# A change to a kernel

A Trainium2 kernel in raw Bass. Each change is traced through the code before it is run; then its result is given, and at the end why.

## The inputs

From the reference program:

~~~python
kernel_name = 'mk_xattn_ffn_d1_seqx_r4_8d5bec'
~~~

The reference program's inputs, by name, type and shape:

~~~text
x: float32 [64, 128, 256]
ctx_768: float32 [64, 128, 192]
L0_xattn_Wq: float32 [256, 1024]
L0_xattn_Wk: float32 [192, 1024]
L0_xattn_Wv: float32 [192, 1024]
L0_xattn_Wo: float32 [1024, 256]
L0_xattn_bo: float32 [256]
L0_xattn_q_down: float32 [256, 32]
L0_xattn_q_up: float32 [32, 1024]
L0_xattn_q_alpha: float32 [1]
L0_xattn_k_down: float32 [192, 32]
L0_xattn_k_up: float32 [32, 1024]
L0_xattn_k_alpha: float32 [1]
L0_xattn_v_down: float32 [192, 32]
L0_xattn_v_up: float32 [32, 1024]
L0_xattn_v_alpha: float32 [1]
L0_xattn_o_down: float32 [1024, 32]
L0_xattn_o_up: float32 [32, 256]
L0_xattn_o_alpha: float32 [1]
L0_xattn_Wk_ipa: float32 [192, 1024]
L0_xattn_Wv_ipa: float32 [192, 1024]
L0_ffn_w1: float32 [1024, 256]
L0_ffn_conv_w: float32 [1024, 1, 3]
L0_ffn_conv_b: float32 [1024]
L0_ffn_w2: float32 [256, 1024]
~~~

## The kernel

This version passes the check below. Parts that the changes do not touch are left out, as marked.

~~~python
from contextlib import ExitStack
import concourse.bass as bass
from concourse import mybir
F32 = mybir.dt.float32
F32R = mybir.dt.float32r
BF16 = mybir.dt.bfloat16
ALU = mybir.AluOpType
ACT = mybir.ActivationFunctionType
AX = mybir.AxisListType
P = 128
SEQS, TOK, DM = 64, 128, 256
CD = 192
HEADS, DH = 16, 64
ID = HEADS * DH
RANK = 32
IPA = 4
ORG = TOK - IPA
HID = 1024
NB = 4
GROUPS = SEQS // NB
T = NB * TOK
PAIRS = HEADS // 2
QUADS = HEADS // 4
CHUNKS = QUADS * NB
HALVES = 2 * CHUNKS
CT = HID // P
LN_EPS = 1e-5
CLIP = 1e-5
MAGIC = 12582912.0
UNITS = 2 + 6 * QUADS
U_Q, U_K, U_V = (0, 3), (1, 4), (2, 5)
# ... lines 32 to 40 stand in the diff
M_QT, M_BC1 = 12, 13
M_F1 = 14
M_TILE = (0, 1, 3, 4, 6, 7, 9, 10)
M_HMAX = M_F1 + M_TILE[-1] + 4
# ... lines 45 to 47 left out
Q2_DVE = len(range(0, CT, 3))
FINISH_HALVES = M_F2[1] + 2
class At:
    def __init__(self, off, reg=None, lo=None, hi=None):
        self.off, self.reg = off, reg
        self.lo, self.hi = (off, off) if reg is None else (lo, hi)
    def shift(self, k):
        return At(self.off + k, self.reg, self.lo + k, self.hi + k)
    def exists(self, first=0):
        return self.lo >= first and self.hi < GROUPS
    def count(self, per, k):
        return per * self.off + k if self.reg is None else self.reg * per + (per * self.off + k)
# ... lines 60 to 65 left out
def need(eng, sem, value):
    if isinstance(value, int) and value <= 0:
        return
    eng.wait_ge(sem, value)
# ... lines 70 to 79 left out
def program(nc, x, ctxT, cipaT, Wq, Wk, Wv, Wo, bo, q_downT, q_up, k_downT, k_up, v_downT, v_up, o_downT, o_up,
            alphas, Wk_ipa, Wv_ipa, w1T, conv_w, conv_b, w2T, out):
    with ExitStack() as ctx:
        def sb(name, shape, dt=F32):
            return ctx.enter_context(nc.sbuf_tensor(name, shape, dt))
        def sem(name):
            return ctx.enter_context(nc.semaphore(name))
        WQ = [sb(f"WQ{i}", [P, 2, ID], F32R) for i in "hl"]
# ... lines 88 to 92 left out
        W1 = sb("W1", [P, 2, HID], BF16)
        W2 = sb("W2", [P, CT, DM], BF16)
        BO = sb("BO", [P, DM])
        CW = sb("CW", [P, CT, 3])
        CB = sb("CB", [P, CT])
        WD = sb("WD", [P, 2])
        IDF = sb("IDF", [P, P])
        IDB = sb("IDB", [P, P], BF16)
        ONES = sb("ONES", [P, P])
# ... lines 102 to 109 left out
        QM = sb("QM", [P, PAIRS, 2, T])
# ... lines 111 to 119 left out
        X2 = sb("X2", [P, NB, DM])
        Q1T = sb("Q1T", [P, 2, T], BF16)
        BC = sb("BC", [P, T])
        GBS = sb("GBS", [P, 4, NB, TOK])
        GB = [GBS[:, i] for i in range(4)]
        H = sb("H", [P, CT, T])
        BS = [sb(f"BS{i}", [P, NB, 6]) for i in range(2)]
# ... lines 127 to 133 left out
        SMALL = sb("SMALL", [P, 8])
# ... lines 135 to 140 left out
        PS = ctx.enter_context(nc.psum_tensor("PS", [P, 8, 512], F32))
# ... lines 142 to 146 left out
        psF = PS[:, 7, :]
        consts, factors_zero, ident = sem("consts"), sem("factors_zero"), sem("ident")
        small_in = sem("small_in")
        w_in = [sem(f"w_in{i}") for i in range(5)]
        du_full, du_used = sem("du_full"), sem("du_used")
        wsum, wsum_all, wscale = sem("wsum"), sem("wsum_all"), sem("wscale")
        w_high, w_low = sem("w_high"), sem("w_low")
        wq_steps = sem("wq_steps")
        kv_full, kv_used, ipa_out = sem("kv_full"), sem("kv_used"), sem("ipa_out")
        zeroed = sem("zeroed")
# ... lines 157 to 162 left out
        c_split = sem("c_split")
# ... lines 164 to 181 left out
        f2_full, fin_done = sem("f2_full"), sem("fin_done")
        out_done = sem("out_done")
        vipa_dram = nc.dram_tensor("v_ipa_rows", [SEQS * IPA, ID], F32, kind="Internal").ap()
        kipa_dram = nc.dram_tensor("k_ipa_columns", [GROUPS, P, PAIRS * NB * IPA], F32, kind="Internal").ap()
# ... lines 186 to 205 stand in the diff
                du.append((q_dn_t, k, q_up_t, c, wq_raw[:, k, 512 * c:512 * c + 512], 0))
        for k, (a, b) in enumerate(((wk_raw, wv_raw), (wkr_raw, wvr_raw))):
            for c in range(2):
                du.append((k_dn_t, k, k_up_t, c, a[:, 512 * c:512 * c + 512], 1))
                du.append((v_dn_t, k, v_up_t, c, b[:, 512 * c:512 * c + 512], 2))
        DU_O = len(du)
        DU_N = DU_O + 4
        splits = [(wq_raw[:, k, :], WQ[0][:, k, :], WQ[1][:, k, :], DH ** -0.5) for k in range(2)]
        splits += [(wk_raw, WK[0][:], WK[1][:], 1.0), (wv_raw, WV[0][:], WV[1][:], 1.0),
                   (wkr_raw, WKR[0][:], WKR[1][:], 1.0), (wvr_raw, WVR[0][:], WVR[1][:], 1.0)]
        splits += [(wo_raw[:, 4 * k:4 * k + 4, :], WO[0][:, 4 * k:4 * k + 4, :], WO[1][:, 4 * k:4 * k + 4, :], 1.0) for k in range(2)]
        du_of_split = [2, 4, 7, 8, 11, 12, 14, 16]
# ... lines 218 to 249 stand in the diff
            def project(g, n):
                if n == 0:
                    need(sp, unit_full, g.count(UNITS, 2 - UNITS))
                    sp.dma_start(XIN[:], seqs(x, g)).then_inc(x_in, 16)
                    need(sp, c_split, g.count(2, 0))
                    i = g.off if g.reg is None else g.reg + g.off
                    sp.dma_start(CRAW[:], ctxT[i][0:P, :]).then_inc(c_in, 16)
                    sp.dma_start(RRAW[0:64, :], ctxT[i][P:CD, :]).then_inc(c_in, 16)
                    sp.dma_start(RRAW[64:128, :], ctxT[i][P:CD, :]).then_inc(c_in, 16)
                if n == N_KI:
                    need(sp, kipa_in, g.count(QUADS, 0))
                    i = g.off if g.reg is None else g.reg + g.off
                    sp.dma_start(KI[:].rearrange("p k n -> p (k n)"), kipa_dram[i]).then_inc(ki_in, 16)
                q = quad_at(n - N_K[0])
                if q is not None:
                    need(sp, o_full, g.count(CHUNKS, 4 * q + NB - CHUNKS))
                    rows_of = vipa_dram.rearrange("(g b j) n -> g j b n", b=NB, j=IPA)
                    i = g.off if g.reg is None else g.reg + g.off
                    sp.dma_start(V[ORG:TOK, :, 256 * q:256 * q + 256],
                                 rows_of[i][:, :, 256 * q:256 * q + 256]).then_inc(vipa_in[q], 16)
            def attend(g, n):
                if n == 12 and g.exists():
                    need(sp, x2_done, g.count(2, 0))
                    sp.dma_start(XRES[:], seqs(x, g)).then_inc(xres_in, 16)
            def finish(g, n):
# ... lines 275 to 281 stand in the diff
                if g.exists():
                    project(g, n + HALVES)
                if g.shift(1).exists(1):
                    project(g.shift(1), n)
                if g.shift(-2).exists():
                    finish(g.shift(-2), n + HALVES)
                if g.shift(-1).exists():
                    finish(g.shift(-1), n)
            run_groups(sp, steps)
            sp.wait_ge(out_done, 16 * GROUPS)
# ... lines 292 to 322 stand in the diff
            def project(g, n):
                if n == N_XT:
                    pe.wait_ge(ln1_done, g.count(1, 1))
                    for k in range(2):
                        bank = unit(g, k)
                        for b in range(NB):
                            m = pe.transpose(bank[:, TOK * b:TOK * b + TOK], XIN[:, b, P * k:P * k + P], IDF[:])
                        m.then_inc(unit_full, 1)
                for a in range(2):
                    q = quad_at(n - N_Q[a])
                    if q is not None:
# ... lines 334 to 336 left out
                        bank = unit(g, 2 + 6 * q + U_Q[a])
# ... lines 338 to 342 left out
                    if q is not None:
                        tile = slice(P * (2 * q + a), P * (2 * q + a) + P)
                        pe.wait_ge(c_split, g.count(2, 2))
                        bank = unit(g, 2 + 6 * q + U_K[a])
# ... lines 347 to 351 left out
                    if q is not None:
                        bank = unit(g, 2 + 6 * q + U_V[a])
# ... lines 354 to 411 left out
            def finish(g, n):
                if n == M_QT:
                    pe.wait_ge(q1_done, g.count(1, 1))
                    need(pe, fin_done, g.count(2, 0))
                    bank = psF.bitcast(BF16).rearrange("p (k b t) -> p k b t", k=2, b=NB)
# ... lines 417 to 420 left out
                if n == M_BC1:
                    pe.wait_ge(diag_done, g.count(2, 1))
                    pe.wait_ge(q1t_done, g.count(1, 1))
                    mm(psF, ONES[:], DIAG.rearrange("p b t -> p (b t)"), start=True, stop=True).then_inc(bc_full, 1)
                j = tile_at(n - M_F1)
                if 0 <= j < CT:
                    if j == 0:
                        pe.wait_ge(bc_done, g.count(2, 1))
                    else:
                        pe.wait_ge(g_done, g.count(CT, j))
# ... lines 431 to 438 left out
                if n == M_BC2:
                    pe.wait_ge(diag_done, g.count(2, 2))
                    mm(psF, ONES[:], DIAG.rearrange("p b t -> p (b t)"), start=True, stop=True).then_inc(bc_full, 1)
                for c in range(2):
                    if n == M_F2[c]:
                        if c == 0:
                            pe.wait_ge(q2_done, g.count(CT, CT))
                        else:
                            pe.wait_ge(fin_done, g.count(2, 1))
                        for b in range(2):
                            tok = slice(TOK * (2 * c + b), TOK * (2 * c + b) + TOK)
# ... lines 450 to 467 stand in the diff
                    project(g.shift(1), n)
                if g.shift(-2).exists():
                    finish(g.shift(-2), n + HALVES)
                if g.shift(-1).exists():
                    finish(g.shift(-1), n)
# ... lines 473 to 489 stand in the diff
                    need(act, unit_full, g.count(UNITS, 0))
                    act.activation(CTH[0][:], CRAW[:], ACT.Identity)
                    act.activation(CTR[:], RRAW[:], ACT.Identity).then_inc(c_high, 1)
                if n == N_XT:
                    for k in range(2):
                        act.wait_ge(unit_full, g.count(UNITS, k + 1))
                        act.activation(XT[0][:, k, :], psU[k], ACT.Identity).then_inc(xt_high, 1)
                for a in range(2):
                    q = quad_at(n - N_Q[a] - 1)
                    if q is not None:
                        u = 2 + 6 * q + U_Q[a]
                        act.wait_ge(unit_full, g.count(UNITS, u + 1))
                        act.activation(QM[0:64, 2 * q + a, 0, :], psU[u % 2][0:64, :], ACT.Identity)
                        act.activation(QM[64:128, 2 * q + a, 1, :], psU[u % 2][64:128, :], ACT.Identity).then_inc(unit_free[u % 2], 1)
                    q = quad_at(n - N_K[a] - 1)
                    if q is not None:
                        u = 2 + 6 * q + U_K[a]
                        act.wait_ge(unit_full, g.count(UNITS, u + 1))
                        act.activation(KT[:, 2 * q + a, :, 0:ORG], psU[u % 2].rearrange("p (b t) -> p b t", b=NB)[:, :, 0:ORG],
                                       ACT.Identity).then_inc(unit_free[u % 2], 1)
                q = quad_at(n - N_V[1] - 1)
                if q is not None:
                    u = 2 + 6 * q + U_V[1]
                    act.wait_ge(unit_full, g.count(UNITS, u + 1))
                    act.activation(V[0:ORG, 2:4, 256 * q:256 * q + 256],
                                   psU[u % 2][0:ORG, :].rearrange("p (b n) -> p b n", b=2), ACT.Identity).then_inc(unit_free[u % 2], 1)
            def attend(g, n, half_of):
                s = n // 2
                gc, c = chunk_at(g, s - 2)
                if half_of == "pt" and gc.exists():
                    act.wait_ge(t_full, gc.count(CHUNKS, c + 1))
                    act.activation(PT[:], psT, ACT.Identity).then_inc(pt_done, 1)
                gc, c = chunk_at(g, s - 3)
                if half_of == "ot" and gc.exists():
                    act.wait_ge(o_full, gc.count(CHUNKS, c + 1))
                    act.activation(OT[0][c % 2][:], psO, ACT.Identity).then_inc(ot_high, 1)
# ... lines 526 to 531 left out
            def finish(g, n):
                if n == M_QT + 1:
                    act.wait_ge(q1t_full, g.count(1, 1))
                    act.activation(Q1T[:].rearrange("p k t -> p (k t)"), psF.bitcast(BF16), ACT.Identity).then_inc(q1t_done, 1)
                for c, m in enumerate((M_BC1 + 1, M_BC2 + 1)):
                    if n == m:
# ... lines 538 to 540 left out
                        else:
                            act.wait_ge(g_done, g.count(CT, CT))
                        act.activation(BC[:], psF, ACT.Identity).then_inc(bc_done, 1)
                j = tile_at(n - M_F1 - 1)
                if 0 <= j < CT:
                    act.wait_ge(g_done, g.count(CT, j + 1))
                    if j < NB:
                        need(act, out_done, g.count(16, 0))
                    act.activation(H[:, j, :].rearrange("p (b t) -> p b t", b=NB), GB[j % 4], ACT.Identity,
                                   bias=CB[:, j:j + 1], scale=CW[:, j, 1:2]).then_inc(t1_done, 1)
                j = tile_at(n - M_F1 - 3)
                if 0 <= j < CT:
# ... lines 553 to 561 stand in the diff
                if n % 2 == 0:
                    attend(g, n, "pt")
                    attend(g, n, "ot")
                if g.exists():
                    project(g, n + HALVES)
                if g.shift(1).exists(1):
                    project(g.shift(1), n)
                if g.shift(-2).exists():
                    finish(g.shift(-2), n + HALVES)
                if g.shift(-1).exists():
                    finish(g.shift(-1), n)
                if n % 2 == 0:
                    attend(g, n, "exp")
# ... lines 575 to 634 stand in the diff
                for b in range(NB):
                    m = dve.bn_aggr(MV[i][:, b, :], BS[i][:, b, :])
                m.then_inc(mv_sem, 1)
                dve.wait_ge(mv_sem, g.count(1, 1))
                dve.tensor_scalar(VE[i][:], MV[i][:, :, 1], LN_EPS, None, ALU.add).then_inc(var_sem, 1)
            def normalise(i, dst, src):
                for b in range(NB):
                    m = dve.tensor_scalar(dst[:, b, :], src[:, b, :], MV[i][:, b, 0:1], RS[i][:, b:b + 1],
                                          ALU.subtract, ALU.mult)
                return m
            def scales(g, i, clip, levels, worth):
                step = lambda k: dve.wait_ge(quant[i], g.count(4, k))
# ... lines 647 to 650 left out
                dve.reciprocal(AR[i][:], AM[i][:]).then_inc(quant[i], 1)
                step(3)
                dve.tensor_scalar(AS[i][:], AR[i][:], levels, None, ALU.mult).then_inc(quant[i], 1)
# ... lines 654 to 657 left out
            def project(g, n):
                if n in (N_STATS, N_STATS + 1):
                    if n == N_STATS:
                        dve.wait_ge(x_in, g.count(16, 16))
                    for b in range(2 * (n - N_STATS), 2 * (n - N_STATS) + 2):
                        m = dve.bn_stats(BS[0][:, b, :], XIN[:, b, :])
                    if n == N_STATS + 1:
                        m.then_inc(ln1_stats, 1)
                if n == N_VAR:
                    variance(g, 0, ln1_stats, ln1_mv, ln1_var)
                if n == N_NORM:
                    dve.wait_ge(ln1_rstd, g.count(1, 1))
                    normalise(0, XIN, XIN).then_inc(ln1_done, 1)
                if n == N_CSPLIT:
                    dve.wait_ge(c_high, g.count(1, 1))
                    dve.tensor_tensor(CTR[64:128, :], RRAW[64:128, :], CTR[64:128, :].bitcast(F32), ALU.subtract).then_inc(c_split, 1)
                if n == N_XT + 1:
                    for k in range(2):
                        dve.wait_ge(xt_high, g.count(2, k + 1))
                        dve.tensor_tensor(XT[1][:, k, :], psU[k], XT[0][:, k, :].bitcast(F32), ALU.subtract).then_inc(unit_free[k], 1)
                q = quad_at(n - N_V[0] - 1)
                if q is not None:
                    u = 2 + 6 * q + U_V[0]
                    dve.wait_ge(unit_full, g.count(UNITS, u + 1))
                    dve.tensor_copy(V[0:ORG, 0:2, 256 * q:256 * q + 256],
                                    psU[u % 2][0:ORG, :].rearrange("p (b n) -> p b n", b=2)).then_inc(unit_free[u % 2], 1)
            def attend_low(g, s):
                gc, c = chunk_at(g, s - 3)
                if gc.exists():
                    dve.wait_ge(ot_high, gc.count(CHUNKS, c + 1))
                    dve.tensor_tensor(OT[1][c % 2][:], psO, OT[0][c % 2][:].bitcast(F32), ALU.subtract).then_inc(ot_done, 1)
            def attend(g, s):
                gc, c = chunk_at(g, s - 1)
                if g.exists():
                    dve.wait_ge(s_full, g.count(CHUNKS, s + 1))
                    dve.tensor_reduce(MX[s % 2][:, 4:8], psS[:, :, ORG:TOK], AX.X, ALU.max, negate=True).then_inc(max_done, 1)
                    dve.tensor_reduce(MX[s % 2][:, 0:4], psS[:, :, 0:ORG], AX.X, ALU.max, negate=True)
                if gc.exists():
                    dve.wait_ge(exp_done, gc.count(CHUNKS, c + 1))
                    dve.tensor_reduce(SU[c % 2][:, 4:8], SM[c % 2][:, :, ORG:TOK], AX.X, ALU.add).then_inc(sum_done, 1)
                if g.exists():
                    dve.wait_ge(max_done, g.count(CHUNKS, s + 1))
                    dve.tensor_tensor(SM[s % 2][:, :, ORG:TOK], psS[:, :, ORG:TOK],
                                      MX[s % 2][:, 4:8].unsqueeze(2).broadcast_to([P, 4, IPA]), ALU.add).then_inc(sub_done, 1)
                if gc.exists():
                    dve.wait_ge(sum_done, gc.count(CHUNKS, c + 1))
                    dve.reciprocal(RC[c % 2][:], SU[c % 2][:]).then_inc(rec_done, 1)
            def finish(g, n):
# ... lines 706 to 712 left out
                for c in range(2):
                    if n == M_X2[c]:
# ... lines 715 to 717 left out
                        dve.tensor_tensor(X2[:, 2 * c:2 * c + 2, :], psY[c], XRES[:, 2 * c:2 * c + 2, :], ALU.add).then_inc(x2_done, 1)
# ... lines 719 to 724 left out
                if n == M_NORM:
                    dve.wait_ge(ln2_rstd, g.count(1, 1))
                    normalise(1, XN2, X2).then_inc(ln2_done, 1)
                    dve.wait_ge(ln2_done, g.count(1, 1))
                    dve.tensor_reduce(AR[0][:], XN2, AX.X, ALU.max, apply_absolute_value=True).then_inc(quant[0], 1)
                if n == M_NORM + 1:
# ... lines 731 to 736 left out
                    dve.tensor_scalar(Q1, XN2, MAGIC, None, ALU.subtract).then_inc(q1_done, 1)
                j = tile_at(n - M_F1 - 2)
                if 0 <= j < CT:
                    dve.wait_ge(t2_done, g.count(CT, j + 1))
                    y = H[:, j, :].rearrange("p (b t) -> p b t", b=NB)
                    dve.scalar_tensor_tensor(out=y[:, :, 0:TOK - 1], in0=GB[j % 4][:, :, 1:TOK], scalar=CW[:, j, 2:3],
                                              in1=y[:, :, 0:TOK - 1], op0=ALU.mult, op1=ALU.add).then_inc(t3_done, 1)
                j = tile_at(n - M_F1 - 1)
                if 0 <= j < CT:
                    dve.wait_ge(t1_done, g.count(CT, j + 1))
                    y = H[:, j, :].rearrange("p (b t) -> p b t", b=NB)
                    dve.scalar_tensor_tensor(out=y[:, :, 1:TOK], in0=GB[j % 4][:, :, 0:TOK - 1], scalar=CW[:, j, 0:1],
                                             in1=y[:, :, 1:TOK], op0=ALU.mult, op1=ALU.add).then_inc(t2_done, 1)
                j = tile_at(n - M_F1)
                if 0 <= j < CT:
                    dve.wait_ge(f1_full, g.count(CT, j + 1))
                    if j == 0:
                        dve.wait_ge(bc_done, g.count(2, 1))
                    if j >= 4:
                        dve.wait_ge(h_done, g.count(CT, j - 3))
                    dve.tensor_tensor(GB[j % 4].rearrange("p b t -> p (b t)"), psF, BC[:], ALU.mult).then_inc(g_done, 1)
                j = tile_at(n - M_F1 - 3)
                if 0 <= j < CT:
                    dve.wait_ge(th_done, g.count(CT, j + 1))
                    y = H[:, j, :].rearrange("p (b t) -> p b t", b=NB)
                    dve.scalar_tensor_tensor(out=y, in0=GB[j % 4], scalar=1.0, in1=y, op0=ALU.add, op1=ALU.mult).then_inc(h_done, 1)
                if n in (M_HMAX, M_HMAX + 1):
                    if n == M_HMAX:
                        dve.wait_ge(h_done, g.count(CT, CT))
                    for b in range(2 * (n - M_HMAX), 2 * (n - M_HMAX) + 2):
                        dve.tensor_reduce(HM[:, b, :], H[:, :, TOK * b:TOK * b + TOK].rearrange("p j t -> p t j"), AX.X, ALU.max,
                                          apply_absolute_value=True).then_inc(hm_done, 1)
                if n == M_HT:
                    dve.wait_ge(ht_full, g.count(1, 1))
                    dve.tensor_reduce(AR[1][:], psF.rearrange("p (b c) -> p b c", b=NB), AX.X, ALU.max).then_inc(quant[1], 1)
                    scales(g, 1, 2 * CLIP, 127.0, 1.0 / 254.0)
                for j in range(0, CT, 3):
                    if n == M_Q2 + j // 3:
                        dve.wait_ge(bc_done, g.count(2, 2))
                        if j >= 4:
                            dve.wait_ge(q2_done, g.count(CT, j - 3))
                        dve.tensor_tensor(GB[j % 4].rearrange("p b t -> p (b t)"), H[:, j, :], BC[:], ALU.mult).then_inc(q2_scaled[0], 1)
                for j in range(CT):
                    if n == M_Q2 + j // 3:
                        if j % 3 == 0:
                            dve.wait_ge(q2_scaled[0], g.count(Q2_DVE, j // 3 + 1))
                        else:
# ... lines 784 to 795 stand in the diff
                    project(g, n + HALVES)
                if g.shift(1).exists(1):
                    project(g.shift(1), n)
                if g.shift(-1).exists():
                    finish(g.shift(-1), n)
# ... lines 801 to 806 stand in the diff
                               pattern=[[-1, P]], channel_multiplier=1).then_inc(ident, 1)
            pool.wait_ge(ident, 2)
            pool.tensor_copy(IDB[:], IDF[:]).then_inc(ident, 1)
            pool.wait_ge(consts, 1)
            def carrier(g, i):
                if g.reg is not None:
                    pool.tensor_tensor(IDLE[1][:, i:i + 1], HALF[:, 0:1], HALF[:, 0:1], ALU.add)
            def project(g, n):
                if n == N_POW:
                    pool.wait_ge(ln1_var, g.count(1, 1))
                    pool.tensor_tensor(RS[0][:], VE[0][:], HALF[:], ALU.pow).then_inc(ln1_rstd, 1)
                if n == N_CSPLIT:
                    pool.wait_ge(c_high, g.count(1, 1))
                    pool.tensor_tensor(CTH[1][:], CRAW[:], CTH[0][:].bitcast(F32), ALU.subtract).then_inc(c_split, 1)
                q = quad_at(n - N_V[0])
                if q is not None:
                    pool.wait_ge(ki_in, g.count(16, 16))
                    need(pool, s_full, g.count(CHUNKS, 4 * q + NB - CHUNKS))
                    carrier(g, q)
                    for a in range(2 * q, 2 * q + 2):
                        m = pool.tensor_copy(KT[:, a, :, ORG:TOK], KI[:, a, :].rearrange("p (b j) -> p b j", b=NB))
                    m.then_inc(kipa_in, 1)
            def attend(g, n):
                s, half = divmod(n, 2)
                gc, c = chunk_at(g, s - 1)
                if half == 0 and gc.exists():
                    pool.wait_ge(rec_done, gc.count(CHUNKS, c + 1))
                    for i, part in enumerate((SM[c % 2][:, :, 0:ORG], SM[c % 2][:, :, ORG:TOK])):
                        shape = [P, 4, (ORG, IPA)[i]]
                        m = pool.tensor_tensor(part, part, RC[c % 2][:, 4 * i:4 * i + 4].unsqueeze(2).broadcast_to(shape), ALU.mult)
                    m.then_inc(p_done, 1)
            def finish(g, n):
                if n == M_POW:
                    pool.wait_ge(ln2_var, g.count(1, 1))
                    pool.tensor_tensor(RS[1][:], VE[1][:], HALF[:], ALU.pow).then_inc(ln2_rstd, 1)
                for j in range(CT):
                    if n == M_Q2 + j // 3 and j % 3:
                        pool.wait_ge(bc_done, g.count(2, 2))
# ... lines 845 to 855 stand in the diff
                    b = (n - 16) // 2
                    pool.wait_ge(xres_in, g.count(16, 16))
                    pool.tensor_tensor(XRES[:, b, :], XRES[:, b, :], BO[:], ALU.add).then_inc(xres_done, 1)
            def steps(g, n):
                if g.exists():
                    project(g, n + HALVES)
                if g.shift(-2).exists():
                    finish(g.shift(-2), n + HALVES)
# ... lines 864 to 898 left out
~~~

## The check

Each version is built for the chip and then run in the instruction-level simulator with its race detector on. The run must end, and the outputs must be finite and agree with the reference within bounds. A version can fail by a data race, a semaphore race, a deadlock, NaN or inf, wrong values, a read of memory that it has not written, or a refusal by the build. The simulator fills memory that was never written with NaN and refuses most reads of bytes that still belong to an earlier tile.

## Change 1, to the kernel above

~~~diff
--- before.py
+++ after.py
@@ -32,9 +32,12 @@
 N_STATS, N_VAR, N_POW, N_NORM = 0, 2, 3, 5
 N_XT = 8
 N_CSPLIT = 8
-N_KI = 6
+N_KI = 10
 N_Q, N_K, N_V = (10, 14), (11, 15), (13, 16)
 N_QUAD = (0, 8, 16, 23)
+TERNARY = 5
+TERNARY_SUM = TERNARY + 4
+EARLY_HALVES = N_XT + 2
 M_X2 = (5, 7)
 M_STATS = 7
 M_POW, M_NORM = 9, 10
@@ -186,20 +189,20 @@
         qm_flat = QM[:].rearrange("p a b t -> p (a b t)")
         wq_raw = qm_flat[:, 0:2048].rearrange("p (k n) -> p k n", k=2)
         wk_raw, wkr_raw, wv_raw, wvr_raw = (qm_flat[:, 2048 + 1024 * i:3072 + 1024 * i] for i in range(4))
-        w1_raw = qm_flat[:, 6144:8192]
+        q_up_t, k_up_t = (qm_flat[:, 6144 + 1024 * i:7168 + 1024 * i] for i in range(2))
         kt_flat = KT[:].rearrange("p a b t -> p (a b t)")
-        w2_raw = kt_flat[:, 0:2048]
+        v_up_t, o_dn_t = (kt_flat[:, 2048 + 1024 * i:3072 + 1024 * i] for i in range(2))
+        x2_flat = X2[:].rearrange("p b d -> p (b d)")
+        q_dn_t, k_dn_t, v_dn_t, o_up_t = (x2_flat[:, 256 * i:256 * i + 256] for i in range(4))
+        wo_raw = GBS[:].rearrange("p i b t -> p (i b t)").rearrange("p (k n) -> p k n", k=PAIRS)
         v_flat = V[:].rearrange("p b n -> p (b n)")
         wki_raw, wkir_raw, wvi_raw, wvir_raw = (v_flat[:, 1024 * i:1024 * i + 1024] for i in range(4))
-        h_flat = H[:].rearrange("p a t -> p (a t)")
-        wo_raw = GBS[:].rearrange("p i b t -> p (i b t)").rearrange("p (k n) -> p k n", k=PAIRS)
-        ki_all = h_flat[:, 0:2048].rearrange("p (g k n) -> p g k n", g=GROUPS, k=PAIRS)
-        q_up_t, k_up_t, v_up_t, o_dn_t = (h_flat[:, 1024 * i:1024 * i + 1024] for i in range(4))
-        x2_flat = X2[:].rearrange("p b d -> p (b d)")
-        q_dn_t, k_dn_t, v_dn_t, o_up_t = (x2_flat[:, 256 * i:256 * i + 256] for i in range(4))
         ci_t = SM[0][:].rearrange("p a t -> p (a t)")[:, 0:256]
         cir_t = SM[1][:].rearrange("p a t -> p (a t)")[:, 0:256]
-        vi_t = kt_flat[:, 2048:4096].rearrange("p (a n) -> p a n", a=2)
+        h_flat = H[:].rearrange("p a t -> p (a t)")
+        ki_all = h_flat[:, 0:2048].rearrange("p (g k n) -> p g k n", g=GROUPS, k=PAIRS)
+        vi_t = h_flat[:, 2048:4096].rearrange("p (a n) -> p a n", a=2)
+        w1_raw, w2_raw = h_flat[:, 0:2048], h_flat[:, 2048:4096]
         du = []
         for k in range(2):
             for c in range(2):
@@ -218,32 +221,6 @@
         block = ctx.enter_context(nc.Block())
         @block.sync
         def _(sp):
-            def rows(t, r, src):
-                return sp.dma_start(t[0:r, :], src)
-            sp.wait_ge(factors_zero, 1)
-            for t, src in ((q_dn_t, q_downT), (k_dn_t[:, 0:CD], k_downT), (v_dn_t[:, 0:CD], v_downT),
-                           (k_dn_t[:, CD:256], k_downT[:, P:CD]), (v_dn_t[:, CD:256], v_downT[:, P:CD]),
-                           (q_up_t, q_up), (k_up_t, k_up), (v_up_t, v_up), (o_dn_t, o_downT), (o_up_t, o_up)):
-                rows(t, RANK, src).then_inc(small_in, 16)
-            sp.dma_start(SMALL[:, 0:4], alphas.broadcast_to([P, 4])).then_inc(small_in, 16)
-            sp.dma_start(BO[:], bo.broadcast_to([P, DM])).then_inc(small_in, 16)
-            sp.dma_start(CW[:], conv_w).then_inc(small_in, 16)
-            sp.dma_start(CB[:], conv_b).then_inc(small_in, 16)
-            sp.dma_start(wq_raw, Wq.rearrange("(k p) n -> p k n", p=P)).then_inc(w_in[0], 16)
-            for t, tr, src in ((wk_raw, wkr_raw, Wk), (wv_raw, wvr_raw, Wv)):
-                sp.dma_start(t, src[0:P, :]).then_inc(w_in[1], 16)
-                sp.dma_start(tr[0:64, :], src[P:CD, :]).then_inc(w_in[1], 16)
-                sp.dma_start(tr[64:128, :], src[P:CD, :]).then_inc(w_in[1], 16)
-            sp.dma_start(wo_raw, Wo.rearrange("(k p) n -> p k n", p=P)).then_inc(w_in[2], 16)
-            sp.dma_start(w1_raw.rearrange("p (k n) -> p k n", k=2), w1T.rearrange("(k p) n -> p k n", p=P)).then_inc(w_in[3], 16)
-            sp.dma_start(w2_raw.rearrange("p (k n) -> p k n", k=CT), w2T.rearrange("(k p) n -> p k n", p=P)).then_inc(w_in[3], 16)
-            for t, tr, src in ((wki_raw, wkir_raw, Wk_ipa), (wvi_raw, wvir_raw, Wv_ipa), (ci_t, cir_t, cipaT)):
-                sp.dma_start(t, src[0:P, :]).then_inc(w_in[4], 16)
-                sp.dma_start(tr[0:64, :], src[P:CD, :]).then_inc(w_in[4], 16)
-            sp.wait_ge(kv_used, 12)
-            sp.dma_start(kipa_dram.rearrange("g p (k n) -> p g k n", k=PAIRS), ki_all).then_inc(ipa_out, 16)
-            sp.dma_start(vipa_dram.rearrange("(a p) n -> p a n", p=P), vi_t).then_inc(ipa_out, 16)
-            sp.wait_ge(ipa_out, 32)
             def seqs(t, g):
                 v = t.rearrange("(g b) t d -> g t b d", b=NB)
                 return v[g.off if g.reg is None else g.reg + g.off]
@@ -275,7 +252,32 @@
                 if n == FINISH_HALVES - 1:
                     sp.wait_ge(fin_done, g.count(2, 2))
                     sp.dma_start(seqs(out, g), OUTT).then_inc(out_done, 16)
-            for n in range(HALVES):
+            for n in range(EARLY_HALVES):
+                project(At(0), n)
+            sp.dma_start(wq_raw, Wq.rearrange("(k p) n -> p k n", p=P)).then_inc(w_in[0], 16)
+            sp.wait_ge(factors_zero, 3)
+            for t, src in ((q_dn_t, q_downT), (q_up_t, q_up), (k_dn_t[:, 0:CD], k_downT), (v_dn_t[:, 0:CD], v_downT),
+                           (k_dn_t[:, CD:256], k_downT[:, P:CD]), (v_dn_t[:, CD:256], v_downT[:, P:CD]),
+                           (k_up_t, k_up), (v_up_t, v_up), (o_dn_t, o_downT), (o_up_t, o_up)):
+                sp.dma_start(t[0:RANK, :], src).then_inc(small_in, 16)
+            for t, src in ((SMALL[:, 0:4], alphas.broadcast_to([P, 4])), (BO[:], bo.broadcast_to([P, DM])),
+                           (CW[:], conv_w), (CB[:], conv_b)):
+                sp.dma_start(t, src).then_inc(small_in, 16)
+            for t, tr, src in ((wk_raw, wkr_raw, Wk), (wv_raw, wvr_raw, Wv)):
+                sp.dma_start(t, src[0:P, :]).then_inc(w_in[1], 16)
+                sp.dma_start(tr[0:64, :], src[P:CD, :]).then_inc(w_in[1], 16)
+                sp.dma_start(tr[64:128, :], src[P:CD, :]).then_inc(w_in[1], 16)
+            for t, tr, src in ((wki_raw, wkir_raw, Wk_ipa), (ci_t, cir_t, cipaT), (wvi_raw, wvir_raw, Wv_ipa)):
+                sp.dma_start(t, src[0:P, :]).then_inc(w_in[4], 16)
+                sp.dma_start(tr[0:64, :], src[P:CD, :]).then_inc(w_in[4], 16)
+            sp.dma_start(wo_raw, Wo.rearrange("(k p) n -> p k n", p=P)).then_inc(w_in[2], 16)
+            sp.wait_ge(kv_used, 12)
+            sp.dma_start(kipa_dram.rearrange("g p (k n) -> p g k n", k=PAIRS), ki_all).then_inc(ipa_out, 16)
+            sp.dma_start(vipa_dram.rearrange("(a p) n -> p a n", p=P), vi_t).then_inc(ipa_out, 16)
+            sp.wait_ge(ipa_out, 32)
+            sp.dma_start(w1_raw.rearrange("p (k n) -> p k n", k=2), w1T.rearrange("(k p) n -> p k n", p=P)).then_inc(w_in[3], 16)
+            sp.dma_start(w2_raw.rearrange("p (k n) -> p k n", k=CT), w2T.rearrange("(k p) n -> p k n", p=P)).then_inc(w_in[3], 16)
+            for n in range(EARLY_HALVES, HALVES):
                 project(At(0), n)
             def steps(g, n):
                 attend(g, n)
@@ -292,31 +294,6 @@
         @block.tensor
         def _(pe):
             mm = pe.matmul
-            pe.wait_ge(small_in, 14 * 16)
-            for i in range(DU_N):
-                need(pe, du_used, i - 4)
-                bank = PS[:, i % 5, :]
-                if i < DU_O:
-                    dn, k, up, c, _, _ = du[i]
-                    mm(bank, dn[:, P * k:P * k + P], up[:, 512 * c:512 * c + 512], start=True, stop=True).then_inc(du_full, 1)
-                else:
-                    for a in range(2):
-                        k = 2 * (i - DU_O) + a
-                        m = mm(bank[:, DM * a:DM * a + DM], o_dn_t[:, P * k:P * k + P], o_up_t, start=True, stop=True)
-                    m.then_inc(du_full, 1)
-            pe.wait_ge(wsum, 2)
-            mm(PS[:, 5, 0:2], ONES[:], SMALL[:, 4:6], start=True, stop=True).then_inc(wsum_all, 1)
-            pe.wait_ge(w_in[4], 6 * 16)
-            for i in range(12):
-                need(pe, kv_used, i - 1)
-                bank = PS[:, 6 + i % 2, :]
-                if i < PAIRS:
-                    mm(bank[:, 0:256], wki_raw[:, P * i:P * i + P], ci_t, start=True, stop=False)
-                    mm(bank[:, 0:256], wkir_raw[0:64, P * i:P * i + P], cir_t[0:64, :], start=False, stop=True).then_inc(kv_full, 1)
-                else:
-                    a, c = divmod(i - PAIRS, 2)
-                    mm(bank, ci_t[:, P * a:P * a + P], wvi_raw[:, 512 * c:512 * c + 512], start=True, stop=False)
-                    mm(bank, cir_t[0:64, P * a:P * a + P], wvir_raw[0:64, 512 * c:512 * c + 512], start=False, stop=True).then_inc(kv_full, 1)
             def unit(g, u):
                 need(pe, unit_free[u % 2], g.count(UNITS // 2, u // 2))
                 return psU[u % 2]
@@ -450,18 +427,54 @@
                             for j in range(CT):
                                 m = mm(psF[:, DM * b:DM * b + DM], Q2[j][:, tok], W2[:, j, :], start=(j == 0), stop=(j == CT - 1))
                         m.then_inc(f2_full, 1)
-            pe.wait_ge(w_low, len(splits))
             pe.wait_ge(ident, 3)
-            pe.wait_ge(du_used, DU_N)
-            pe.wait_ge(wscale, 1)
+            for n in range(EARLY_HALVES):
+                project(At(0), n)
+            pe.wait_ge(small_in, 14 * 16)
+            def lora_product(i):
+                need(pe, du_used, i - 4)
+                bank = PS[:, i % 5, :]
+                if i < DU_O:
+                    dn, k, up, c, _, _ = du[i]
+                    mm(bank, dn[:, P * k:P * k + P], up[:, 512 * c:512 * c + 512], start=True, stop=True).then_inc(du_full, 1)
+                else:
+                    for a in range(2):
+                        k = 2 * (i - DU_O) + a
+                        m = mm(bank[:, DM * a:DM * a + DM], o_dn_t[:, P * k:P * k + P], o_up_t, start=True, stop=True)
+                    m.then_inc(du_full, 1)
+            for i in range(DU_O):
+                lora_product(i)
+            pe.wait_ge(w_in[4], 6 * 16)
+            pe.wait_ge(du_used, DU_O)
+            for i in range(12):
+                need(pe, kv_used, i - 2)
+                bank = PS[:, i % 3, :]
+                if i < PAIRS:
+                    mm(bank[:, 0:256], wki_raw[:, P * i:P * i + P], ci_t, start=True, stop=False)
+                    mm(bank[:, 0:256], wkir_raw[0:64, P * i:P * i + P], cir_t[0:64, :], start=False, stop=True).then_inc(kv_full, 1)
+                else:
+                    a, c = divmod(i - PAIRS, 2)
+                    mm(bank, ci_t[:, P * a:P * a + P], wvi_raw[:, 512 * c:512 * c + 512], start=True, stop=False)
+                    mm(bank, cir_t[0:64, P * a:P * a + P], wvir_raw[0:64, 512 * c:512 * c + 512], start=False, stop=True).then_inc(kv_full, 1)
             pe.wait_ge(kv_used, 12)
-            for n in range(HALVES):
+            for i in range(DU_O, DU_N):
+                lora_product(i)
+            pe.wait_ge(w_low, 6)
+            for n in range(EARLY_HALVES, HALVES):
                 project(At(0), n)
             pe.wait_ge(zeroed, 2)
-            pe.wait_ge(wscale, 4)
+            pe.wait_ge(w_low, len(splits))
+            def ternary(g, n):
+                if g.off == 0 and n == TERNARY_SUM:
+                    pe.wait_ge(wsum, 2)
+                    mm(psF[:, 0:2], ONES[:], SMALL[:, 4:6], start=True, stop=True).then_inc(wsum_all, 1)
+                if g.off == 1 and n == 0:
+                    pe.wait_ge(wscale, 4)
             def steps(g, n):
                 attend(g, n)
                 attend_out(g, n)
+                if g.reg is None:
+                    ternary(g, n)
                 if g.exists():
                     project(g, n + HALVES)
                 if g.shift(1).exists(1):
@@ -473,17 +486,6 @@
             run_groups(pe, steps)
         @block.scalar
         def _(act):
-            for i, (raw, high, _, factor) in enumerate(splits):
-                act.wait_ge(du_used, du_of_split[i])
-                act.activation(high, raw, ACT.Identity, scale=factor).then_inc(w_high, 1)
-            for i in range(12):
-                act.wait_ge(kv_full, i + 1)
-                bank = PS[:, 6 + i % 2, :]
-                if i < PAIRS:
-                    act.activation(ki_all[:, :, i, :], bank[:, 0:256].rearrange("p (g n) -> p g n", g=GROUPS), ACT.Identity).then_inc(kv_used, 1)
-                else:
-                    a, c = divmod(i - PAIRS, 2)
-                    act.activation(vi_t[:, a, 512 * c:512 * c + 512], bank, ACT.Identity).then_inc(kv_used, 1)
             def project(g, n):
                 if n == N_CSPLIT:
                     act.wait_ge(c_in, g.count(48, 48))
@@ -553,9 +555,27 @@
                     act.wait_ge(t3_done, g.count(CT, j + 1))
                     act.activation(GB[j % 4], H[:, j, :].rearrange("p (b t) -> p b t", b=NB), ACT.Tanh,
                                    scale=0.5).then_inc(th_done, 1)
-            for n in range(HALVES):
-                if n == N_Q[0]:
-                    act.wait_ge(zeroed, 2)
+            for n in range(EARLY_HALVES):
+                project(At(0), n)
+            def high_part(i):
+                raw, high, _, factor = splits[i]
+                act.wait_ge(du_used, du_of_split[i])
+                act.activation(high, raw, ACT.Identity, scale=factor).then_inc(w_high, 1)
+            for i in range(6):
+                high_part(i)
+            for i in range(12):
+                act.wait_ge(kv_full, i + 1)
+                bank = PS[:, i % 3, :]
+                if i < PAIRS:
+                    act.activation(ki_all[:, :, i, :], bank[:, 0:256].rearrange("p (g n) -> p g n", g=GROUPS), ACT.Identity).then_inc(kv_used, 1)
+                else:
+                    a, c = divmod(i - PAIRS, 2)
+                    act.activation(vi_t[:, a, 512 * c:512 * c + 512], bank, ACT.Identity).then_inc(kv_used, 1)
+            for i in range(6, len(splits)):
+                high_part(i)
+            act.wait_ge(w_low, 6)
+            act.wait_ge(du_used, DU_N)
+            for n in range(EARLY_HALVES, HALVES):
                 project(At(0), n)
             act.wait_ge(small_in, 14 * 16)
             def steps(g, n):
@@ -575,60 +595,10 @@
             run_groups(act, steps)
         @block.vector
         def _(dve):
-            dve.memset(x2_flat, 0.0)
-            dve.memset(h_flat, 0.0).then_inc(factors_zero, 1)
+            dve.memset(x2_flat, 0.0).then_inc(factors_zero, 1)
             dve.memset(ONES[:], 1.0)
             dve.memset(HALF[:], -0.5).then_inc(consts, 1)
-            dve.wait_ge(small_in, 14 * 16)
-            dve.tensor_scalar(SMALL[:, 0:4], SMALL[:, 0:4], 1.0 / RANK, None, ALU.mult).then_inc(wq_steps, 1)
-            dve.wait_ge(wq_steps, 1)
-            dve.wait_ge(w_in[0], 16)
-            dve.wait_ge(w_in[1], 6 * 16)
-            dve.wait_ge(w_in[2], 16)
-            low = 0
-            def low_part(i):
-                raw, high, lo_, factor = splits[i]
-                dve.wait_ge(w_high, i + 1)
-                dve.scalar_tensor_tensor(out=lo_, in0=raw, scalar=factor, in1=high.bitcast(F32),
-                                         op0=ALU.mult, op1=ALU.subtract).then_inc(w_low, 1)
-            for i in range(DU_N):
-                dve.wait_ge(du_full, i + 1)
-                bank = PS[:, i % 5, :]
-                if i < DU_O:
-                    raw, k = du[i][4], du[i][5]
-                else:
-                    a = 2 * (i - DU_O)
-                    raw, k, bank = wo_raw[:, a:a + 2, :], 3, bank.rearrange("p (a n) -> p a n", a=2)
-                dve.scalar_tensor_tensor(out=raw, in0=bank, scalar=SMALL[:, k:k + 1], in1=raw,
-                                         op0=ALU.mult, op1=ALU.add).then_inc(du_used, 1)
-                while low < len(splits) and du_of_split[low] + 3 <= i:
-                    low_part(low)
-                    low += 1
-            while low < len(splits):
-                low_part(low)
-                low += 1
-            dve.wait_ge(w_in[3], 32)
-            for i, raw in enumerate((w1_raw, w2_raw)):
-                dve.tensor_reduce(SMALL[:, 4 + i:5 + i], raw, AX.X, ALU.add, apply_absolute_value=True).then_inc(wsum, 1)
-            dve.wait_ge(wsum_all, 1)
-            dve.tensor_scalar(WD[:], PS[:, 5, 0:2], 1.0 / (HID * DM), CLIP, ALU.mult, ALU.max).then_inc(wscale, 1)
-            dve.wait_ge(wscale, 1)
-            dve.reciprocal(SMALL[:, 6:8], WD[:]).then_inc(wscale, 1)
-            dve.wait_ge(wscale, 2)
-            for i, raw in enumerate((w1_raw, w2_raw)):
-                dve.tensor_scalar(raw, raw, SMALL[:, 6 + i:7 + i], MAGIC, ALU.mult, ALU.add).then_inc(wq_steps, 1)
-            for i, raw in enumerate((w1_raw, w2_raw)):
-                dve.wait_ge(wq_steps, 2 + i)
-                dve.tensor_scalar(raw, raw, MAGIC, 1.0, ALU.subtract, ALU.min).then_inc(wq_steps, 1)
-            for i, (raw, w) in enumerate(((w1_raw, W1), (w2_raw, W2))):
-                dve.wait_ge(wq_steps, 4 + i)
-                dve.tensor_scalar(w[:].rearrange("p a n -> p (a n)"), raw, -1.0, None, ALU.max).then_inc(wscale, 1)
-            dve.wait_ge(wscale, 4)
-            dve.memset(QM[0:64, :, 1, :], 0.0).then_inc(zeroed, 1)
-            dve.memset(QM[64:128, :, 0, :], 0.0).then_inc(zeroed, 1)
-            dve.wait_ge(kv_used, 12)
-            def stats(g, i, src, b):
-                dve.bn_stats(BS[i][:, b, :], src[:, b, :])
+            dve.memset(qm_flat[:, 6144:8192], 0.0).then_inc(factors_zero, 1)
             def variance(g, i, stats_sem, mv_sem, var_sem):
                 dve.wait_ge(stats_sem, g.count(1, 1))
                 dve.memset(IDLE[0][:, i:i + 1], 0.0)
@@ -784,12 +754,79 @@
                             dve.wait_ge(q2_scaled[1], g.count(CT - Q2_DVE, j - j // 3))
                         dve.tensor_scalar(Q2[j], GB[j % 4].rearrange("p b t -> p (b t)"), MAGIC, MAGIC,
                                           ALU.add, ALU.subtract).then_inc(q2_done, 1)
-            for n in range(HALVES):
+            for n in range(EARLY_HALVES):
                 project(At(0), n)
+            dve.wait_ge(small_in, 14 * 16)
+            dve.tensor_scalar(SMALL[:, 0:4], SMALL[:, 0:4], 1.0 / RANK, None, ALU.mult).then_inc(wq_steps, 1)
+            dve.wait_ge(wq_steps, 1)
+            dve.wait_ge(w_in[0], 16)
+            low = 0
+            def low_part(i):
+                raw, high, lo_, factor = splits[i]
+                dve.wait_ge(w_high, i + 1)
+                dve.scalar_tensor_tensor(out=lo_, in0=raw, scalar=factor, in1=high.bitcast(F32),
+                                         op0=ALU.mult, op1=ALU.subtract).then_inc(w_low, 1)
+            for i in range(DU_N):
+                dve.wait_ge(du_full, i + 1)
+                bank = PS[:, i % 5, :]
+                if i == 4:
+                    dve.wait_ge(w_in[1], 6 * 16)
+                if i == DU_O:
+                    while low < 6:
+                        low_part(low)
+                        low += 1
+                    dve.wait_ge(w_in[2], 16)
+                if i < DU_O:
+                    raw, k = du[i][4], du[i][5]
+                else:
+                    a = 2 * (i - DU_O)
+                    raw, k, bank = wo_raw[:, a:a + 2, :], 3, bank.rearrange("p (a n) -> p a n", a=2)
+                dve.scalar_tensor_tensor(out=raw, in0=bank, scalar=SMALL[:, k:k + 1], in1=raw,
+                                         op0=ALU.mult, op1=ALU.add).then_inc(du_used, 1)
+                while low < 6 and du_of_split[low] + 3 <= i:
+                    low_part(low)
+                    low += 1
+            dve.wait_ge(kv_used, 12)
+            for i in range(6, len(splits)):
+                low_part(i)
+            for n in range(EARLY_HALVES, HALVES):
+                project(At(0), n)
+            raws = ((w1_raw, W1), (w2_raw, W2))
+            def ternary_abs(i):
+                dve.wait_ge(w_in[3], 32)
+                dve.tensor_reduce(SMALL[:, 4 + i:5 + i], raws[i][0], AX.X, ALU.add, apply_absolute_value=True).then_inc(wsum, 1)
+            def ternary_scale():
+                dve.wait_ge(wsum_all, 1)
+                dve.tensor_scalar(WD[:], psF[:, 0:2], 1.0 / (HID * DM), CLIP, ALU.mult, ALU.max).then_inc(wscale, 1)
+                dve.wait_ge(wscale, 1)
+                dve.reciprocal(SMALL[:, 6:8], WD[:]).then_inc(wscale, 1)
+            def ternary_round(i):
+                dve.wait_ge(wscale, 2)
+                dve.tensor_scalar(raws[i][0], raws[i][0], SMALL[:, 6 + i:7 + i], MAGIC, ALU.mult, ALU.add).then_inc(wq_steps, 1)
+            def ternary_min(i):
+                dve.wait_ge(wq_steps, 2 + i)
+                dve.tensor_scalar(raws[i][0], raws[i][0], MAGIC, 1.0, ALU.subtract, ALU.min).then_inc(wq_steps, 1)
+            def ternary_max(i):
+                dve.wait_ge(wq_steps, 4 + i)
+                dve.tensor_scalar(raws[i][1][:].rearrange("p a n -> p (a n)"), raws[i][0], -1.0, None, ALU.max).then_inc(wscale, 1)
+            def ternary(n):
+                step = (n - TERNARY) // 2 if n >= TERNARY and (n - TERNARY) % 2 == 0 else None
+                if step in (0, 1):
+                    ternary_abs(step)
+                if step == 3:
+                    ternary_scale()
+                if step in (4, 5):
+                    ternary_round(step - 4)
+                if step in (6, 7):
+                    ternary_min(step - 6)
+                if step in (8, 9):
+                    ternary_max(step - 8)
             def steps(g, n):
                 if n % 2 == 0:
                     attend(g, n // 2)
                     attend_low(g, n // 2)
+                if g.reg is None and g.off == 0:
+                    ternary(n)
                 if g.shift(-2).exists():
                     finish(g.shift(-2), n + HALVES)
                 if g.exists():
@@ -801,6 +838,7 @@
             run_groups(dve, steps)
         @block.gpsimd
         def _(pool):
+            pool.memset(kt_flat[:, 2048:4096], 0.0).then_inc(factors_zero, 1)
             pool.memset(IDF[:], 0.0).then_inc(ident, 1)
             pool.wait_ge(ident, 1)
             pool.affine_select(out=IDF[:], in_=IDF[:], compare_op=ALU.not_equal, fill=1.0, base=0,
@@ -845,11 +883,17 @@
                         if j >= 4:
                             pool.wait_ge(q2_done, g.count(CT, j - 3))
                         pool.tensor_tensor(GB[j % 4].rearrange("p b t -> p (b t)"), H[:, j, :], BC[:], ALU.mult).then_inc(q2_scaled[1], 1)
-            for n in range(HALVES):
-                if n == N_V[0]:
-                    pool.wait_ge(kv_used, 12)
-                    pool.wait_ge(ipa_out, 32)
-                    pool.wait_ge(wscale, 4)
+            for n in range(EARLY_HALVES):
+                project(At(0), n)
+            pool.wait_ge(w_low, 6)
+            pool.wait_ge(du_used, DU_O)
+            pool.wait_ge(c_split, 2)
+            pool.memset(QM[0:64, :, 1, :], 0.0).then_inc(zeroed, 1)
+            pool.wait_ge(zeroed, 1)
+            pool.memset(QM[64:128, :, 0, :], 0.0).then_inc(zeroed, 1)
+            pool.wait_ge(zeroed, 2)
+            pool.wait_ge(du_used, DU_N)
+            for n in range(EARLY_HALVES, HALVES):
                 project(At(0), n)
             def residual(g, n):
                 if n in (16, 18, 20, 22) and g.exists():
~~~

### Trace

1. Hunks in order.
- Constants: `N_KI` 6→10, new `TERNARY=5`, `TERNARY_SUM=9`, `EARLY_HALVES=10`.
- Aliases: `q_up_t,k_up_t` to QM 6144:8192; `v_up_t,o_dn_t` to KT 2048:4096; `vi_t`, `w1_raw`, `w2_raw` to H.
- SP: early project, then loads, `factors_zero` wait 3, `w_in[3]` loads last.
- PE: early project before LoRA; kv banks `i % 3`; wsum product in psF during steps.
- ACT: high parts 0..5, kv copies, high parts 6..7, then late project; its `zeroed` wait goes.
- DVE: H memset gone, QM tail memset added; ternary work spread over group 0; `stats` removed; zeroing moves away.
- Pool: KT memset, QM zeroing; waits on `kv_used`, `ipa_out`, `wscale` go.

2. Factor zeroing. Are rows 32..127 of the factor tiles written? DVE memsets `x2_flat` and `qm_flat[:, 6144:8192]`, Pool memsets `kt_flat[:, 2048:4096]`; each increments once. `sp.wait_ge(factors_zero, 3)` needs all three. The earlier `wq_raw` load touches QM 0:2048 only. The q/k/v/o tiles lie inside the three zeroed regions, and k/v columns 192:256 are loaded by the extra transfers. Every byte is covered.

3. Early project, n=0..9. SP loads XIN, CRAW, RRAW; its needs are ≤0. DVE stats at 0 and 1, variance at 2; Pool at 3 reads HALF behind `pool.wait_ge(consts, 1)`; DVE normalises at 5; PE at 8 waits `ln1_done` 1 and earlier `ident` 3. ACT at 8 waits `c_in` 48 and `unit_full` 1, 2; DVE at 9 waits `xt_high`. XT low at n=9 is inside range(10). None of these waits depends on weight loading, and Pool's c_split half follows ACT's `c_high`. No cycle.

4. PSUM banks. Does LoRA in banks 0..4 overwrite psU while DVE still reads it? PE does not wait `unit_free` before `lora_product(0)`. The psU definition is in omitted lines. Shapes give psU two banks, psS, psT, psO one each, psY two, psF bank 7. The printed lines do not place psU; kv leaving 6,7 and wsum leaving 5 fit psU at 5,6, but this is only indirect. No printed line shows a conflict, so this remains a residual risk.

5. LoRA rotation. `DU_O`=12, `DU_N`=16. i=5 uses bank 0, needs `du_used` 1; i=11 bank 1, needs 7. kv starts after `du_used` 12: i=0 bank 0; i=3 bank 0 needs `kv_used` 1; i=11 bank 2 needs 9, freeing i=8. Then `kv_used` 12, and i=12..15 take banks 2,3,4,0 with needs 8..11. Each bank reuse follows its reader.

6. Startup deadlock. DVE at i=12 first waits `du_full` 13, before low parts 4 and 5. PE gives 13 after `kv_used` 12. ACT does kv after high parts 4 and 5, which need `du_used` 11 and 12; DVE has already given 12. PE waits `w_low` 6 only after issuing i=15. High 6 needs `du_used` 14, high 7 needs 16; DVE gives them with no wait on w_low. Low 0 runs at i=5 with `w_high` 1, high 0 needing `du_used` 2. DVE's final low 6,7 need w_high 7,8, which ACT issues before its late project. SP has issued `w_in[4]` before it waits `kv_used` 12. The chain resolves.

7. Raw loads. DVE waits `w_in[0]` before i=0, `w_in[1]` at i=4 (first wk product), `w_in[2]` at i=12. ACT's high reads follow via du_used. wk completes at index 6 (7 used), wv 8, wkr 11, wvr 12: this matches `du_of_split`. Ordered.

8. QM reuse. Pool zeroes after `w_low` 6 and `du_used` 12: raw readers and the PE reads of q_up/k_up have ended. ACT no longer waits zeroed, so at n=11 it may write alongside Pool. ACT writes [0:64,...,0] and [64:128,...,1]; Pool writes [0:64,...,1] and [64:128,...,0]. The bytes are disjoint. ACT's own waits `w_low` 6 and `du_used` 16 cover old contents. PE waits `zeroed` 2 before attend.

9. KT reuse. `o_dn_t` is read by products 12..15. ACT and Pool both wait `du_used` 16 before late project. KT must be plain F32, since SP previously loaded `w2_raw` there without a cast. Its new use as fp32 matmul operand is like that of H.

10. V and IPA. wki/wvi are in V until kv ends. DVE waits `kv_used` 12, ACT consumed all kv itself, SP waits `kv_used` 12 and `ipa_out` 32 before its first V load at n=11. Pool lost its `ipa_out` wait, but reads KI behind `ki_in` 16, whose load SP issues at n=10 after `ipa_out` 32; moving N_KI past EARLY_HALVES is what makes this hold. In later groups KI at n=10 waits `kipa_in`, last raised at 13+23=36, i.e. n=4: ordered.

11. H. ki_all fills 0:2048 (16·8·16), vi_t 2048:4096, all written by ACT; the missing memset leaves nothing unread-initialised, because products write all 128 rows. w1/w2 loads follow `ipa_out` 32. Apart from the in-place ternary rounds and mins on `w1_raw` and `w2_raw`, the other H writers belong to finish, first active for group 0 in steps off=1.

12. Ternary schedule on DVE: n=5,7 abs; n=9 none; n=11 scale; 13,15 round; 17,19 min; 21,23 max. PE at n=9 waits `wsum` 2, raised at DVE n=5,7, whose inputs come from PE n≤7. DVE n=11 waits `wsum_all` 1. wq_steps: 1 at startup, rounds 2,3, mins 4,5; waits 2+i and 4+i agree. wscale: 1, 2, then 3,4. PE at off=1, n=0 waits 4, before any W1 use at n≥14. Does this need group 1 peeled? `exists` for shift(-2) must hold over a register range, so a register loop starting at 0 or 1 would skip finish; the `run_groups` lines are left out.

13. psF. Sum product at n=9, read at n=11; next PE write is M_QT in off=1, behind wscale 4 and `q1_done`. `WD` and `SMALL[:, 6:8]` are behind wscale waits. First ACT H write at off=1 n=15 waits `g_done`, which depends on f1, which PE issued after wscale 4. Closed.

14. X2 and GBS. X2 factors are last read by product 15, long before X2 is written in off=1. wo_raw in GBS is read until low 7; the first GB write afterwards comes from DVE. PE waits w_low 8 before attend, which also covers banks 0..4.

15. Removed `stats`. Printed code uses `bn_stats` directly in project; the LN2 lines are left out, so a use there cannot be excluded, though no printed call names it.

16. Weighing. No printed line leads to a fault. The riskiest new access is late project over QM and KT, closed by ACT's `w_low` 6 and `du_used` DU_N; the open points are psU's banks and hidden lines. The forecast is a pass, with a data race as the leading alternative.

Verdict before the run: it passes the check (chance of passing: 84 in 100).

### Result

The version passed the check.

## Why change 1 passed

A near version produced NaN or inf:

~~~text
NonfiniteError: k_ipa_columns has 16384 nan elements, 100%
~~~

From that version to this one:

~~~diff
--- before.py
+++ after.py
@@ -33,5 +33,5 @@
 N_XT = 8
 N_CSPLIT = 8
-N_KI = 6
+N_KI = 10
 N_Q, N_K, N_V = (10, 14), (11, 15), (13, 16)
 N_QUAD = (0, 8, 16, 23)
~~~

The easiest break was the KI round trip through DRAM. SP now runs `for n in range(EARLY_HALVES): project(At(0), n)` before the kv products exist, and `project` loads KI from `kipa_dram[i]` at `n == N_KI`. For group 0 its only wait, `need(sp, kipa_in, g.count(QUADS, 0))`, has value 0 and vanishes. `N_KI = 10` equals `EARLY_HALVES = N_XT + 2`, so the load falls in the late loop, after `sp.wait_ge(kv_used, 12)`, the store of `ki_all` and `sp.wait_ge(ipa_out, 32)` on the same queue.

The near version has `N_KI = 6`, inside the early range, so the load is issued before anything is stored. The message names `k_ipa_columns` with 16384 NaN elements, 100%. One group's slice is P × PAIRS·NB·IPA = 128 × 128 = 16384, so the whole of group 0's block was unwritten. The kernel before the change also had 6, but there every `project` call on SP came after `sp.wait_ge(ipa_out, 32)`. Pool's dropped `ipa_out` wait is covered by `ki_in`, which follows that same load. The rule comes from the code's order and the check's NaN fill.

The trace in hindsight. Step 10 decided it: "moving N_KI past EARLY_HALVES is what makes this hold". The near run confirms it (10 is the first late trip, strictly equal to EARLY_HALVES). Step 12 is false in "whose inputs come from PE n≤7": `ternary_abs` reads w1_raw and w2_raw, loaded by SP, behind `dve.wait_ge(w_in[3], 32)`. Its other numbers, and those of steps 5 to 7, recount correctly. Step 4 rested on unprinted bank definitions, step 9 inferred KT's dtype, step 12 left the peeling of group 1 open, and step 15 left hidden `stats` uses open. The pass settles these for the checker only; behaviour on a chip is not run.

To carry over. When part of a prologue is hoisted above the stores that fill a DRAM scratch tensor, list which trips now run early and check that every load of that scratch still falls after the wait on its store, above all where the first group's own semaphore wait is zero.
